# A change to a kernel

A Trainium2 kernel in raw Bass. Each change is traced through the code before it is run; then its result is given, and at the end why.

## The kernel

This version passes the check below. Parts that the changes do not touch are left out, as marked.

~~~python
import concourse.bass as bass
from concourse import mybir
from contextlib import ExitStack
def gnn_two_layers(nc, x, src_t, dst_t, etype_t, weight_t, dst_c, edge_cols,
                   we1, be1, we2, be2, wn1, bn1, wn2, bn2, w_rel, b_rel, out):
    f32, bf16, i32, u32 = mybir.dt.float32, mybir.dt.bfloat16, mybir.dt.int32, mybir.dt.uint32
    ALU, ACT, AX = mybir.AluOpType, mybir.ActivationFunctionType, mybir.AxisListType
    ds = bass.ds
    P = 128
    NPAD, D = x.shape
    TPG = 7
    NG = NPAD // (P * TPG)
    NTILE = NG * TPG
    TC = 4
    CH = TC * P
    NCH = src_t.shape[1] // TC
    NROW = dst_c.shape[0]
    NPAIR = NCH // 2
    SL = 4
    W = 32
    EA = edge_cols.shape[1] // 2
    H1 = we2.shape[0]
    H2 = wn2.shape[0]
    QR = H1 + H2
    R = w_rel.shape[0]
    RANGE_AT = 4
    MAXPASS = (NPAD + W - 1) // W
    TOP = NPAD - W
    KEY = W + 2
    EPS = 1e-5
    SUP = 16
    NSUP = NCH // SUP
    FED_ROWS = P // SUP
    FED_AT = 13
    NQ = (NCH + SL - 1) // SL
    assert NG % 2 == 0 and NCH % 2 == 0 and NCH > 2 * SL and TC * H1 == P and 2 * H2 == P and 2 * EA == P and 3 * W <= P
    assert NQ % 2 == 0 and W == 32
    QP = max(q for q in range(1, P + 1) if NROW % q == 0)
    QC = NROW // QP
    p_tab = nc.dram_tensor("p_tab", [NPAD, H1], f32).ap()
    qr_tab = nc.dram_tensor("qr_tab", [NPAD, QR], f32).ap()
    h_tab = nc.dram_tensor("h_tab", [NPAD, D], f32).ap()
    base_d = nc.dram_tensor("base_d", [QP, QC], f32).ap()
    range_d = nc.dram_tensor("range_d", [QP, QC], f32).ap()
    ctx = ExitStack()
    with ctx:
        def sb(name, shape, dt=f32):
            return ctx.enter_context(nc.sbuf_tensor(name, shape, dt))
        def sem(name):
            return ctx.enter_context(nc.semaphore(name))
        def slot_sems(name, n=SL):
            return [sem(f"{name}{k}") for k in range(n)]
        w_node = sb("w_node", [P, P])
# ... lines 54 to 65 left out
        ident = sb("ident", [P, P])
# ... lines 67 to 82 left out
        base_i = sb("base_i", [P, NROW], i32)
# ... lines 84 to 91 left out
        PQ = 4
        assert QC * CH + NROW + 2 * TPG * P <= 2 * NCH * TC and 2 * TPG * P <= SL * TC * D
        pqr_late = late[:, QC * CH + NROW:QC * CH + NROW + 2 * TPG * P]
        HB = 4
# ... lines 96 to 104 left out
        def in_shared(n):
            nonlocal taken
            taken += n
            return shared[:, taken - n:taken]
        ea = [in_shared(TC * EA) for s in range(SL)]
        prow = [in_shared(TC * H1).rearrange("p (t o) -> p t o", o=H1) for s in range(SL)]
# ... lines 111 to 116 left out
        RW = R * W
        hot_rel = [shared[:, k * TC * RW:(k + 1) * TC * RW].rearrange("p (t n) -> p t n", n=RW) for k in range(2)]
        rel_sums = [h[k].rearrange("p j d -> p (j d)")[:, 0:2 * RW].rearrange("p (r c n) -> p r c n", r=R, c=2) for k in range(2)]
        et_w = [sb(f"et_w{s}", [P, TC, R]) for s in range(SL)]
        w_sums = [sb(f"w_sums{k}", [R, 2, W]) for k in range(2)]
        offset = [sb(f"offset{k}", [P, 2 * TC]) for k in range(2)]
        key = [sb(f"key{k}", [P, 2 * TC]) for k in range(2)]
        idx = [sb(f"idx{k}", [P, SL * TC], i32) for k in range(2)]
        qr_f = [sb(f"qr_f{s}", [3 * W, QR]) for s in range(SL)]
        qr_w = [sb(f"qr_w{s}", [3 * W, QR], bf16) for s in range(SL)]
        hot = [sb(f"hot{s}", [P, TC, W]) for s in range(SL)]
        hotT = [sb(f"hotT{s}", [3 * W, CH], bf16) for s in range(2)]
        h1_sb = sb("h1_sb", [P, P])
        h2_sb = sb("h2_sb", [P, 2 * P])
        tile_sums = sb("tile_sums", [P, D])
        fed_rows = h[2][:, 0:4, :].rearrange("p (k f) d -> p k f d", f=2)
        fed_ids = [h[3].rearrange("p j d -> p (j d)")[0:1, 2 * k * P:2 * (k + 1) * P].bitcast(i32) for k in range(2)]
        bank = [ctx.enter_context(nc.psum_tensor(f"bank{k}", [P, 512], f32)) for k in range(8)]
        ps_h1, ps_msg1, ps_h2, ps_msg2, ps_tiles, ps_agg = bank[0:6]
# ... lines 136 to 164 left out
        pass_step = sem("pass_step")
        idx_landed, ea_landed = slot_sems("idx_landed", 2), slot_sems("ea_landed")
        qr_landed, prow_landed = slot_sems("qr_landed"), slot_sems("prow_landed")
        dst_wide_landed = slot_sems("dst_wide_landed")
        h1_summed, h2_summed, hot_built = slot_sems("h1_summed"), slot_sems("h2_summed"), slot_sems("hot_built")
        split_hi, split_lo = slot_sems("split_hi"), slot_sems("split_lo")
        split_res, split_mid = sem("split_res"), sem("split_mid")
        msg1_summed, msg2_summed = sem("msg1_summed"), sem("msg2_summed")
        tiles_summed, chunk_summed = sem("tiles_summed"), sem("chunk_summed")
        h1_done, msg1_done, h2_done = sem("h1_done"), sem("msg1_done"), sem("h2_done")
        msg2_biased, msg2_done = sem("msg2_biased"), sem("msg2_done")
        tiles_copied, agg_added = sem("tiles_copied"), sem("agg_added")
        idx1_landed, rows_landed = slot_sems("idx1_landed", 2), slot_sems("rows_landed")
# ... lines 178 to 189 left out
        N_NODE_CONST = len(w_node_parts)
# ... lines 191 to 202 left out
        N_CONST = len(edge_consts)
        assert N_CONST <= 3 * (NG - 2)
        HALVES = ((0, 4), (4, TPG))
        SLOT_USES = [(NCH - s + SL - 1) // SL for s in range(SL)]
        HALF_USES = [(NPAIR + 1) // 2, NPAIR // 2]
        class Chunk:
            def __init__(self, m, quad, u):
                self.m, self.slot, q = m, u % SL, quad + u // SL
                self.quad = q
                self.i = q * SL + self.slot
                self.turn = m * SLOT_USES[self.slot] + q
                self.n = m * NCH + self.i
        class Pair:
            def __init__(self, m, quad, u):
                quad, self.half = quad + u // 2, u % 2
                self.chunks = [Chunk(m, quad, 2 * self.half + k) for k in range(2)]
                self.turn = m * HALF_USES[self.half] + quad
                self.other_turn = m * HALF_USES[1 - self.half] + quad + self.half
                self.n = m * NPAIR + 2 * quad + self.half
                self.m, self.quad = m, quad
                self.tiles = ds((quad * SL + 2 * self.half) * TC, 2 * TC)
        def paired(m_, eng, step):
            L = (NPAIR - 2) // 2
            at = lambda i, quad=0: Pair(m_, quad + i // 2, i % 2)
            step(at(0), None, at(1))
            with eng.Fori(0, L) as quad:
                for i in range(1, 3):
                    step(at(i, quad), at(i - 1, quad), at(i + 1, quad))
            for i in range(2 * L + 1, NPAIR):
                step(at(i), at(i - 1), at(i + 1) if i + 1 < NPAIR else None)
            step(None, at(NPAIR - 1), None)
        def group(t, g, n=1):
            return t[:, g * TPG:(g + n) * TPG, :]
        def banks_of(k, n):
            return bank[2 * (k % n)], bank[2 * (k % n) + 1]
        def tiles_of(ps, n):
            return ps[:, 0:n * P].rearrange("p (j d) -> p j d", d=P)
        def wait_if(eng, semaphore, count):
            if count > 0:
                eng.wait_ge(semaphore, count)
        def all_chunks(eng, m, step):
            with eng.Fori(0, NCH // SL) as quad:
                for u in range(SL):
                    step(Chunk(m, quad, u))
            for u in range(NCH % SL):
                step(Chunk(m, NCH // SL, u))
        def all_quads(eng, m, step):
            with eng.Fori(0, NQ // 2 - 1) as two:
                for k in range(2):
                    for u in range(SL):
                        step(Chunk(m, two * 2 + k, u), k, m * (NQ // 2) + two)
            for k in range(2):
                for u in range(min(SL, NCH - (NQ - 2 + k) * SL)):
                    step(Chunk(m, NQ - 2 + k, u), k, m * (NQ // 2) + (NQ // 2 - 1))
        assert NSUP % 2 == 0 and NCH == NSUP * SUP + FED_AT + 1 and 2 * SUP % (2 * SL) == 0
        LONE_USES = [NSUP // 2 + 1, NSUP // 2]
        class Lone:
            def __init__(self, m, two, half):
                self.m, self.half = m, half
                self.k = two * 2 + half
                self.turn = m * LONE_USES[half] + two
                self.ids_turn = m * (NSUP + 1) + self.k
        def superchunks(eng, m, step):
            with eng.Fori(0, NSUP // 2) as two:
                for half in range(2):
                    for u in range(SUP):
                        quad = (half * SUP + u) // SL
                        step(Chunk(m, two * (2 * SUP // SL) + quad, u % SL), u, quad % 2,
                             m * (NQ // 2) + two * (SUP // SL) + quad // 2, Lone(m, two, half), Lone(m, two + half, 1 - half))
            for u in range(NCH - NSUP * SUP):
                quad = NSUP * SUP // SL + u // SL
                step(Chunk(m, quad, u % SL), u, quad % 2, m * (NQ // 2) + quad // 2, Lone(m, NSUP // 2, 0), None)
        def tiles_gathered(c, u, lone):
            if c.slot != FED_AT % SL:
                return TC * c.turn + TC
            return (c.m * (TC * SLOT_USES[c.slot] - 2 * (NSUP + 1)) + lone.k * (TC * SUP // SL - 2)
                    + (TC * (u // SL + 1) - 2 * (u >= FED_AT)))
        def feed(eng, f, lone, piece, landed):
            _, at = nc.values_load_multi_w_load_instructions(
                fed_ids[lone.half][0:1, f * P + piece * FED_ROWS:f * P + (piece + 1) * FED_ROWS], engines=(eng.engine,),
                min_val=0, max_val=NPAD - 1, skip_runtime_bounds_check_because="a source node's number is below the number of nodes")
            for k, row in enumerate(at):
                p = piece * FED_ROWS + k
                eng.dma_start(fed_rows[p:p + 1, lone.half, f, :], h_tab[ds(row, 1), :]).then_inc(landed[lone.half], 16)
        def feed_step(eng, f, lead, u, lone, after, landed):
            first = FED_AT - lead - SUP + 1
            if u - first < SUP:
                feed(eng, f, lone, u - first, landed)
            elif after:
                if u == first + SUP:
                    eng.wait_ge(fed_ids_landed, 16 * after.ids_turn + 16)
                    hold(eng)
                feed(eng, f, after, u - first - SUP, landed)
        def feed_first(eng, f, lead, m, landed):
            eng.wait_ge(fed_ids_landed, 16 * Lone(m, 0, 0).ids_turn + 16)
            hold(eng)
            for piece in range(SUP - 1 - FED_AT + lead):
                feed(eng, f, Lone(m, 0, 0), piece, landed)
        def quads_after_first(eng, m, step):
            for k in range(2):
                for u in range(SL):
                    step(Chunk(m, k, u), k, k > 0)
            with eng.Fori(1, NQ // 2 - 1) as two:
                for k in range(2):
                    for u in range(SL):
                        step(Chunk(m, two * 2 + k, u), k, True)
            for k in range(2):
                for u in range(min(SL, NCH - (NQ - 2 + k) * SL)):
                    step(Chunk(m, NQ - 2 + k, u), k, True)
        def pipelined(m_, eng, step):
            L = (NCH - 3) // SL
            assert 2 + SL * L + 2 < NCH
            at = lambda i, quad=0: Chunk(m_, quad + i // SL, i % SL) if not isinstance(quad, int) or i < NCH else None
            step(at(0), None, None, at(1), at(2), at(3))
            step(at(1), at(0), None, at(2), at(3), at(4))
            with eng.Fori(0, L) as quad:
                for i in range(2, SL + 2):
                    step(*(at(k, quad) for k in (i, i - 1, i - 2, i + 1, i + 2, i + 3)))
            for i in range(2 + SL * L, NCH):
                step(*(at(k) for k in (i, i - 1, i - 2, i + 1, i + 2, i + 3)))
            step(None, at(NCH - 1), at(NCH - 2), None, None, None)
            step(None, None, at(NCH - 1), None, None, None)
        def all_free(eng, *semaphores):
            for semaphore in semaphores:
                eng.nop(nofuse=True).then_inc(semaphore, 1)
        def hold(eng):
            eng.nop(nofuse=True)
        def number_of_passes(eng):
            eng.wait_ge(passes_set, 1)
            return eng.value_load(passes_i[0:1, 0:1], min_val=1, max_val=MAXPASS)
        def window_start(eng, c):
            return eng.value_load(base_i[0:1, ds(c.i, 1)], min_val=0, max_val=TOP)
        def node_rows(t, group, n=1):
            return t[ds(group * (TPG * P), n * TPG * P), :].rearrange("(j p) d -> p j d", p=P)
        def wide(ap, n):
            p, a = ap.shape
            return ap.rearrange("p (a b) -> p a b", b=1).broadcast_to([p, a, n])
        def tiled(ap, n):
            p, a = ap.shape
            return ap.rearrange("p (b a) -> p b a", b=1).broadcast_to([p, n, a])
        @block.sync
        def _(sp):
            def load_x(g):
                sp.dma_start(group(res, g), node_rows(x, g)).then_inc(x_landed[g], 16)
            def load_idx(quad, k, landed):
                if isinstance(quad, int) and quad == NQ - 1:
                    n = NCH * TC - quad * SL * TC
                else:
                    n = SL * TC
                sp.dma_start(idx[k][:, 0:n], src_t[:, ds(quad * (SL * TC), n)]).then_inc(landed[k], 16)
            for g in range(2):
                load_x(g)
            for there, source in w_node_parts:
                sp.dma_start(there, source).then_inc(node_consts_landed, 16)
            for g in range(2, 5):
                load_x(g)
            sp.dma_start(dst_rows[:, :, :], dst_c.rearrange("(q k) e -> q k e", q=QP)).then_inc(dst_landed, 16)
            for g in range(5, NG):
                load_x(g)
            load_idx(0, 0, idx_landed)
            load_idx(1, 1, idx_landed)
            sp.dma_start(dst_f[:, :].bitcast(i32), dst_t).then_inc(dstf_landed, 16)
            sp.wait_ge(zeroed, 5)
            for g in range(NG):
                sp.wait_ge(pqr_copied, 2 * g + 2)
                sp.dma_start(node_rows(p_tab, g), pqr[g % PQ][:, :, 0:H1]).then_inc(p_stored[g % PQ], 16)
                sp.dma_start(node_rows(qr_tab, g), pqr[g % PQ][:, :, H1:P]).then_inc(p_stored[g % PQ], 16)
                if g == RANGE_AT - 2:
                    sp.wait_ge(range_set, 3)
# ... lines 372 to 377 left out
                for there, source in edge_consts[3 * g:3 * g + 3]:
                    sp.dma_start(there, source).then_inc(consts_landed, 16)
            passes = number_of_passes(sp)
            def tables_stored(eng):
                for k in range(PQ):
                    eng.wait_ge(p_stored[k], 32 * ((NG - k + PQ - 1) // PQ))
            def layer0_pass(m):
                sp.wait_ge(pass_ready, m + 1)
                hold(sp)
                def step(c, k, later):
                    s = c.slot
                    sp.wait_ge(h1_summed[s], c.turn + 1)
                    hold(sp)
                    sp.dma_start(ea[s][:, :], edge_cols[ds(c.i, 1), :, :].rearrange("c p n -> (c p) n")).then_inc(ea_landed[s], 16)
                    sp.wait_ge(hot_built[s], c.turn + 1)
                    hold(sp)
                    sp.dma_start(dst_wide[s], dst_c[ds(c.i, 1), :].rearrange("c e -> (c e)").partition_broadcast(3 * W))\
                      .then_inc(dst_wide_landed[s], 16)
                    if s == SL - 1 and later:
                        load_idx(c.quad + 1, 1 - k, idx_landed)
                    start = window_start(sp, c)
                    sp.wait_ge(split_hi[s], c.turn + 1)
                    hold(sp)
                    sp.dma_start(qr_f[s][:, :], qr_tab[ds(start, W), :].rearrange("(a w) o -> a w o", a=1).broadcast_to([3, W, QR]))\
                      .then_inc(qr_landed[s], 16)
                quads_after_first(sp, m, step)
                for s in range(SL):
                    sp.wait_ge(h1_summed[s], m * SLOT_USES[s] + SLOT_USES[s] + 1)
                    hold(sp)
                load_idx(0, 0, idx_landed)
                load_idx(1, 1, idx_landed)
            tables_stored(sp)
            with sp.Fori(0, passes) as m:
                layer0_pass(m)
            for k in range(2):
                sp.wait_ge(idx_landed[k], passes * (16 * NQ // 2) + 16)
                hold(sp)
            load_idx(0, 0, idx1_landed)
            sp.dma_start(et_key.bitcast(i32), etype_t).then_inc(ids_landed, 16)
            sp.dma_start(w_f, weight_t).then_inc(weight_landed, 16)
            for g in range(NG):
                sp.wait_ge(h_done, NG + g + 1)
                sp.dma_start(node_rows(h_tab, g), h[g % HB]).then_inc(h_stored[g % HB], 16)
            passes = number_of_passes(sp)
            passes = number_of_passes(sp)
            def load_ids(lone):
                sp.dma_start(fed_ids[lone.half], src_t[:, ds((lone.k * SUP + FED_AT) * TC, 2)].rearrange("p o -> o p"),
                             allow_slow_non_contiguous=True).then_inc(fed_ids_landed, 16)
            def layer1_pass(m):
                def step(c, u, k, two, lone, after):
                    if c.slot == 1 and not (after is None and u > NCH - NSUP * SUP - SL):
                        sp.wait_ge(rows_landed[0], 16 * TC * c.turn + 16 * TC)
                        hold(sp)
                        load_idx(c.quad + 1, 1 - k, idx1_landed)
                    if u == 5 and after:
                        load_ids(after)
                    feed_step(sp, 0, 0, u, lone, after, sp_row_landed)
# ... lines 435 to 453 left out
        def _(pool):
# ... lines 455 to 461 left out
            for k in range(3):
                pool.wait_ge(ramps_set, k + 2)
                pool.iota(row_i[k * W:(k + 1) * W, :], [[0, 1]], base=0, channel_multiplier=1).then_inc(ramps_set, 1)
            pool.wait_ge(ramps_set, 5)
            pool.memset(ident[:, :], 0.0).then_inc(ident_set, 1)
            pool.wait_ge(ident_set, 1)
            pool.affine_select(out=ident[:, :], in_=ident[:, :], compare_op=ALU.not_equal, fill=1.0, base=0,
                               pattern=[[-1, P]], channel_multiplier=1).then_inc(ident_set, 1)
            def gather(c, k, two, table, rows_of, used, idx_there, landed, tiles=range(TC)):
                s = c.slot
                pool.wait_ge(used[s], c.turn + 1)
                hold(pool)
                pool.wait_ge(idx_there[k], 16 * two + 16)
                hold(pool)
                for t in tiles:
                    pool.indirect_dma_start(
                        out=rows_of[s][:, t, :], out_offset=None, in_=table,
                        in_offset=bass.IndirectOffsetOnAxis(ap=idx[k][:, s * TC + t:s * TC + t + 1], axis=0),
                    ).then_inc(landed[s], 16)
            passes = number_of_passes(pool)
            for k in range(PQ):
                pool.wait_ge(p_stored[k], 32 * ((NG - k + PQ - 1) // PQ))
            with pool.Fori(0, passes) as m:
                all_quads(pool, m, lambda c, k, two: gather(c, k, two, p_tab, prow, h1_summed, idx_landed, prow_landed))
            for g in range(NG):
                pool.wait_ge(agg_transposed, 2 * g + 2)
                pool.memset(agg[:, g * TPG * P:(g + 1) * TPG * P], 0.0).then_inc(agg_cleared, 1)
            for k in range(HB):
                pool.wait_ge(h_stored[k], 16 * ((NG - k + HB - 1) // HB))
            passes = number_of_passes(pool)
            def step1(c, u, k, two, lone, after):
                gather(c, k, two, h_tab, rows, scattered, idx1_landed, rows_landed, range(2 if u == FED_AT else 0, TC))
            with pool.Fori(0, passes) as m:
                superchunks(pool, m, step1)
        @block.scalar
        def _(act):
            all_free(act, *sums_copied, *split_hi)
            def std_of(n, g):
                act.wait_ge(aggr_done, n + 1)
                act.activation(std[:, g * TPG:(g + 1) * TPG], mv[:, g * TPG:(g + 1) * TPG, 1], ACT.Sqrt, bias=eps_col[:, 0:1])\
                   .then_inc(std_done, 1)
            def normalise(n, g):
                act.wait_ge(shift_done, n + 1)
                for j in range(TPG):
                    at = g * TPG + j
                    ins = act.activation(h[g % HB][:, j, :], res[:, at, :], ACT.Relu, bias=shift[:, at:at + 1],
                                         scale=rstd[:, at:at + 1])
                ins.then_inc(h_done, 1)
            def copy_hT(g):
                for a, (t0, t1) in enumerate(HALVES):
                    act.wait_ge(h_transposed, 2 * g + a + 1)
                    act.activation(agg[:, (g * TPG + t0) * P:(g * TPG + t1) * P], banks_of(2 * g, 4)[a][:, 0:(t1 - t0) * P], ACT.Copy)\
                       .then_inc(hT_copied, 1)
# ... lines 515 to 529 left out
            def split_first(c):
                s = c.slot
                act.wait_ge(qr_landed[s], 16 * c.turn + 16)
                act.activation(ps_split[s], qr_f[s][0:2 * W, :], ACT.Copy)
                act.activation(qr_w[s][:, :], qr_f[s][:, :], ACT.Copy).then_inc(split_hi[s], 1)
            def split_second(c):
                act.wait_ge(split_res, c.n + 1)
                act.activation(qr_w[c.slot][0:2 * W, :], ps_split[c.slot], ACT.Copy).then_inc(split_mid, 1)
            def relu_h2(c):
                act.wait_ge(h2_summed[c.slot], c.turn + 2)
                act.activation(h2_sb[:, :], ps_h2[:, 0:2 * P], ACT.Relu, bias=bn1_col[:, 0:1]).then_inc(h2_done, 1)
            def copy_tile_sums(c):
                act.wait_ge(tiles_summed, c.n + 1)
                act.activation(tile_sums[:, :], ps_tiles[:, 0:D], ACT.Copy).then_inc(tiles_copied, 1)
            def relu_msg1(c):
                act.wait_ge(msg1_summed, c.n + 1)
                act.activation(msg1_sb[:, :], ps_msg1[:, :], ACT.Relu, bias=be2_col[:, 0:1]).then_inc(msg1_done, 1)
            def relu_msg2(c):
                act.wait_ge(msg2_biased, c.n + 1)
                act.activation(msg2_sb[:, :], msg2_sb[:, :], ACT.Relu).then_inc(msg2_done, 1)
            act.wait_ge(consts_landed, 16 * N_CONST)
            passes = number_of_passes(act)
            def step(c, before, before2, after, after2, after3):
                if before:
                    relu_h2(before)
                if before2:
                    copy_tile_sums(before2)
                if c:
                    relu_msg1(c)
                if before:
                    relu_msg2(before)
                if after2:
                    split_second(after2)
                if after3:
                    split_first(after3)
# ... lines 565 to 570 left out
            act.wait_ge(ids_landed, 16)
            act.activation(et_key, et_key.bitcast(i32), ACT.Copy, scale=float(KEY), bias=1.0).then_inc(edges_set, 1)
            def copy_mid(g):
                t0, t1 = HALVES[1]
                act.wait_ge(agg_transposed, 2 * g + 2)
                act.activation(group(res, g)[:, t0:t1, :], tiles_of(banks_of(g, 3)[1], t1 - t0), ACT.Copy).then_inc(mid_copied, 1)
# ... lines 577 to 586 left out
            def copy_sums(c, u, k, two, lone, after):
                half, k = c.slot // 2, c.slot % 2
                if k == 0:
                    act.wait_ge(projected[half], c.m * HALF_USES[half] + c.quad + 1)
                act.wait_ge(scattered[c.slot], c.turn + 2)
                act.activation(rel_sums[half][:, :, k, :], bank[c.slot][:, 0:RW].rearrange("p (r n) -> p r n", n=W), ACT.Copy)
                act.activation(w_sums[half][:, k, :], bank[c.slot][0:R, RW:RW + W], ACT.Copy).then_inc(sums_copied[c.slot], 1)
                feed_step(act, 1, 2, u, lone, after, act_row_landed)
# ... lines 595 to 600 left out
        def _(dve):
            all_free(dve, agg_added, *hot_built, *pair_added)
            def statistics(n, g):
                for j in range(TPG):
                    ins = dve.bn_stats(stats[:, g % 2, j, :], res[:, g * TPG + j, :])
                ins.then_inc(stats_done, 1)
                dve.wait_ge(stats_done, n + 1)
                for j in range(TPG):
                    ins = dve.bn_aggr(mv[:, g * TPG + j, :], stats[:, g % 2, j, :])
                ins.then_inc(aggr_done, 1)
            def scales(n, g):
                there = slice(g * TPG, (g + 1) * TPG)
                dve.wait_ge(std_done, n + 1)
                dve.reciprocal(rstd[:, there], std[:, there]).then_inc(rstd_done, 1)
                dve.wait_ge(rstd_done, n + 1)
                dve.scalar_tensor_tensor(out=shift[:, there], in0=mv[:, there, 0], scalar=-1.0, in1=rstd[:, there],
                                         op0=ALU.mult, op1=ALU.mult).then_inc(shift_done, 1)
            def copy_pqr(g):
                if g >= PQ:
                    dve.wait_ge(p_stored[g % PQ], 32 * (g // PQ))
                for a, (t0, t1) in enumerate(HALVES):
                    dve.wait_ge(pqr_ready, 2 * g + a + 1)
                    dve.tensor_copy(pqr[g % PQ][:, t0:t1, :], tiles_of(banks_of(2 * g + 1, 4)[a], t1 - t0)).then_inc(pqr_copied, 1)
            def least_and_range():
                dve.wait_ge(dst_landed, 16)
                dve.tensor_reduce(least[:, :], dst_rows[:, :, :].bitcast(u32), AX.X, ALU.min).then_inc(range_set, 1)
                dve.tensor_reduce(most[:, :], dst_rows[:, :, :], AX.X, ALU.max).then_inc(range_set, 1)
                dve.wait_ge(range_set, 2)
                dve.tensor_tensor(most[:, :], most[:, :], least[:, :], ALU.subtract).then_inc(range_set, 1)
            def ramps():
                dve.wait_ge(ramps_set, 5)
                dve.tensor_copy(iota_key[:, :, :], iota_key_i[:, :, :])
                dve.tensor_copy(iota_f[:, :], iota_i[:, :])
                dve.tensor_copy(row_f[:, :], row_i[:, :]).then_inc(prep_step, 1)
                dve.wait_ge(ident_set, 2)
                dve.tensor_tensor(fold_tiles[:, :], ident[:, 0:W], ident[:, W:2 * W], ALU.add).then_inc(fold_step, 1)
                for t in range(2, TC):
                    dve.wait_ge(fold_step, t - 1)
                    dve.tensor_tensor(fold_tiles[:, :], fold_tiles[:, :], ident[:, t * W:(t + 1) * W], ALU.add).then_inc(fold_step, 1)
            def first_windows():
                dve.tensor_scalar_min(base_c[:, :], base0[:, :], float(TOP)).then_inc(pass_step, 1)
                dve.wait_ge(pass_step, 1)
                dve.tensor_copy(base_i[:, :], base_c[:, :]).then_inc(pass_ready, 1)
            def count_passes():
                dve.wait_ge(range_back, 32)
                dve.tensor_reduce(range_max[:, :], range_row[:, :], AX.X, ALU.max).then_inc(range_step, 1)
                dve.wait_ge(range_step, 1)
                dve.tensor_copy(range_i[:, 0:1], range_max[:, :]).then_inc(range_step, 1)
                dve.wait_ge(range_step, 2)
                dve.tensor_single_scalar(range_i[:, 1:2], range_i[:, 0:1], 5, ALU.logical_shift_right).then_inc(range_step, 1)
                dve.wait_ge(range_step, 3)
                dve.tensor_scalar_add(passes_i[:, :], range_i[:, 1:2], 1).then_inc(passes_set, 1)
# ... lines 653 to 667 left out
            def set_windows(m, step, ready, steps):
                dve.tensor_scalar_add(base_f[:, :], base_f[:, :], float(W)).then_inc(step, 1)
                dve.wait_ge(step, steps + 1)
                dve.tensor_scalar_min(base_c[:, :], base_f[:, :], float(TOP)).then_inc(step, 1)
                dve.wait_ge(step, steps + 2)
                dve.tensor_copy(base_i[:, :], base_c[:, :]).then_inc(ready, 1)
            def match_window(c):
                return dve.scalar_tensor_tensor(
                    out=hot[c.slot][:, :, :], in0=tiled(ps_iota, TC), scalar=base_c[:, ds(c.i, 1)],
                    in1=wide(dst_f[:, ds(c.i * TC, TC)], W), op0=ALU.add, op1=ALU.is_equal)
# ... lines 678 to 687 left out
            def build_hot(c):
                s = c.slot
                match_window(c)
                dve.wait_ge(dst_wide_landed[s], 16 * c.turn + 16)
                hold(dve)
                dve.scalar_tensor_tensor(out=hotT[s % 2][:, :], in0=dst_wide[s], scalar=base_c[0:3 * W, ds(c.i, 1)],
                                         in1=ps_row.broadcast_to([3 * W, CH]), op0=ALU.subtract, op1=ALU.is_equal)\
                   .then_inc(hot_built[s], 1)
            def remainder(c, before=None):
                s = c.slot
                dve.wait_ge(split_hi[s], c.turn + 2)
                if before:
                    last_part(before)
                dve.tensor_tensor(ps_split[s], ps_split[s], qr_w[s][0:2 * W, :], ALU.subtract).then_inc(split_res, 1)
            def last_part(c):
                s = c.slot
                dve.wait_ge(split_mid, c.n + 1)
                dve.tensor_tensor(qr_w[s][0:W, :], ps_split[s][0:W, :], qr_w[s][0:W, :], ALU.subtract).then_inc(split_lo[s], 1)
            def relu_h1(c):
                dve.wait_ge(h1_summed[c.slot], c.turn + 2)
                dve.tensor_scalar(h1_sb[:, :], ps_h1[:, 0:P], be1_col[:, 0:1], 0.0, ALU.add, ALU.max).then_inc(h1_done, 1)
            def add_chunk(c):
                start = window_start(dve, c)
                dve.wait_ge(chunk_summed, c.n + 1)
                dve.wait_ge(agg_added, c.n + 1)
                dve.tensor_tensor(agg[:, ds(start, W)], agg[:, ds(start, W)], ps_agg[:, 0:W], ALU.add).then_inc(agg_added, 1)
            def bias_msg2(c):
                dve.wait_ge(msg2_summed, c.n + 1)
                dve.tensor_tensor(msg2_sb[:, :], ps_msg2[:, :], bn2_rep[:, :], ALU.add).then_inc(msg2_biased, 1)
            def step(c, before, before2, after, after2, after3):
                if c:
                    relu_h1(c)
                if after2:
                    remainder(after2, after)
                elif after:
                    last_part(after)
                if after:
                    build_hot(after)
                if before2:
                    add_chunk(before2)
                if before:
                    bias_msg2(before)
# ... lines 730 to 737 left out
            def add_mid(g):
                t0, t1 = HALVES[0]
                there = group(res, g)[:, t0:t1, :]
                dve.wait_ge(agg_transposed, 2 * g + 1)
                dve.tensor_tensor(there, there, tiles_of(banks_of(g, 3)[0], t1 - t0), ALU.add).then_inc(mid_added, 1)
# ... lines 743 to 785 left out
            def add_pair(p):
                for n, c in enumerate(p.chunks):
                    start = window_start(dve, c)
                    dve.wait_ge(projected[p.half], p.turn + 2)
                    if n == 0:
                        dve.wait_ge(pair_added[p.half], p.turn + 1)
                        dve.wait_ge(pair_added[1 - p.half], p.other_turn + 1)
                    else:
                        dve.wait_ge(half_added, p.n + 1)
                    dve.tensor_tensor(agg[:, ds(start, W)], agg[:, ds(start, W)], bank[4 + p.half][:, n * W:(n + 1) * W],
                                      ALU.add).then_inc(pair_added[p.half] if n else half_added, 1)
            def step1(pair, before, after):
                if after:
                    build_hot1(after)
                if before:
                    add_pair(before)
# ... lines 802 to 814 left out
        def _(pe):
            all_free(pe, *h1_summed, *h2_summed, *scattered, *projected)
            pe.wait_ge(ident_set, 2)
            def transpose_h(g):
                pe.wait_ge(h_done, g + 1)
                wait_if(pe, hT_copied, 2 * (g - 1))
                for a, (t0, t1) in enumerate(HALVES):
                    for j in range(t0, t1):
                        ins = pe.transpose(banks_of(2 * g, 4)[a][:, (j - t0) * P:(j - t0 + 1) * P], h[g % HB][:, j, :], ident[:, :])
                    ins.then_inc(h_transposed, 1)
            def project_nodes(g):
                wait_if(pe, pqr_copied, 2 * (g - 1))
                for a, (t0, t1) in enumerate(HALVES):
                    pe.wait_ge(hT_copied, 2 * g + a + 1)
                    for j in range(t0, t1):
                        ins = pe.matmul(banks_of(2 * g + 1, 4)[a][:, (j - t0) * P:(j - t0 + 1) * P],
                                        agg[:, (g * TPG + j) * P:(g * TPG + j + 1) * P], w_node[:, :], start=True, stop=True)
                    ins.then_inc(pqr_ready, 1)
            pe.wait_ge(node_consts_landed, 16 * N_NODE_CONST)
            for g in range(NG + 1):
                if g < NG:
                    transpose_h(g)
                if g >= 1:
                    project_nodes(g - 1)
            pe.wait_ge(pqr_copied, 2 * NG)
            pe.wait_ge(consts_landed, 16 * N_CONST)
            pe.wait_ge(fold_step, TC - 1)
            def sum_h1(c):
                s = c.slot
                pe.wait_ge(ea_landed[s], 16 * c.turn + 16)
                for q in range(2):
                    pe.matmul(ps_h1[:, 0:P], w1_pair[:, q, :], ea[s][:, q * P:(q + 1) * P], start=(q == 0), stop=False)
                pe.wait_ge(split_lo[s], c.turn + 1)
                pe.wait_ge(hot_built[s], c.turn + 2)
                for t in range(TC):
                    pe.matmul(ps_h1[t * H1:(t + 1) * H1, 0:P], qr_w[s][:, 0:H1], hotT[s % 2][:, t * P:(t + 1) * P],
                              start=False, stop=False)
                pe.wait_ge(prow_landed[s], 16 * TC * c.turn + 16 * TC)
                pe.matmul(ps_h1[:, 0:P], prow[s][:, :, :].rearrange("p t o -> p (t o)"), ident[:, :], start=False, stop=True)\
                  .then_inc(h1_summed[s], 1)
            def sum_msg1(c):
                pe.wait_ge(h1_done, c.n + 1)
                for t in range(TC):
                    ins = pe.matmul(ps_msg1[:, t * P:(t + 1) * P], w2_tile[:, t, :], h1_sb[:, :], start=True, stop=True)
                ins.then_inc(msg1_summed, 1)
            def sum_h2(c):
                s = c.slot
                pe.wait_ge(msg1_done, c.n + 1)
                for a in range(2):
                    there = ps_h2[a * H2:(a + 1) * H2, 0:2 * P]
                    cols = slice(a * 2 * P, (a + 1) * 2 * P)
                    pe.matmul(there, wn1_msg[:, :], msg1_sb[:, cols], start=True, stop=False)
                    ins = pe.matmul(there, qr_w[s][:, H1:QR], hotT[s % 2][:, cols], start=False, stop=True)
                ins.then_inc(h2_summed[s], 1)
            def sum_msg2(c):
                pe.wait_ge(h2_done, c.n + 1)
                for t in range(TC):
                    a, b = t // 2, t % 2
                    ins = pe.matmul(ps_msg2[:, t * P:(t + 1) * P], h2_sb[:, b * P:(b + 1) * P], wn2_half[:, a, :],
                                    start=True, stop=True)
                ins.then_inc(msg2_summed, 1)
            def sum_tiles(c):
                pe.wait_ge(msg2_done, c.n + 1)
                for t in range(TC):
                    ins = pe.matmul(ps_tiles[t * W:(t + 1) * W, 0:D], hot[c.slot][:, t, :], msg2_sb[:, t * P:(t + 1) * P],
                                    start=True, stop=True)
                ins.then_inc(tiles_summed, 1)
            def sum_chunk(c):
                pe.wait_ge(tiles_copied, c.n + 1)
                pe.wait_ge(agg_added, c.n + 1)
                pe.matmul(ps_agg[:, 0:W], tile_sums[:, :], fold_tiles[:, :], start=True, stop=True).then_inc(chunk_summed, 1)
            passes = number_of_passes(pe)
            def step(c, before, before2, after, after2, after3):
                if before:
                    sum_h2(before)
                if c:
                    sum_h1(c)
                if before2:
                    sum_tiles(before2)
                if c:
                    sum_msg1(c)
                if before2:
                    sum_chunk(before2)
                if before:
                    sum_msg2(before)
            with pe.Fori(0, passes) as m:
                pipelined(m, pe, step)
            pe.wait_ge(agg_added, passes * NCH + 1)
            for g in range(NG):
                (t0, t1), (t2, t3) = HALVES
# ... lines 905 to 907 left out
                for j in range(t0, t1):
                    at = (g * TPG + j) * P
                    ins = pe.transpose(first[:, (j - t0) * P:(j - t0 + 1) * P], agg[:, at:at + P], ident[:, :])
                ins.then_inc(agg_transposed, 1)
                pe.matmul(second[:, 0:(t3 - t2) * P], ident[:, :], group(res, g)[:, t2:t3, :].rearrange("p j d -> p (j d)"),
                          start=True, stop=False)
# ... lines 914 to 933 left out
            def project(p):
                for c in p.chunks:
                    pe.wait_ge(sums_copied[c.slot], c.turn + 2)
                pe.wait_ge(pair_added[p.half], p.turn + 1)
                there = bank[4 + p.half][:, 0:2 * W]
                for r in range(R):
                    pe.matmul(there, w_rel_sb[:, r, :], rel_sums[p.half][:, r, :, :].rearrange("p c n -> p (c n)"),
                              start=(r == 0), stop=False)
                pe.matmul(there, b_rel_sb[:, :], w_sums[p.half][:, :, :].rearrange("p c n -> p (c n)"), start=False, stop=True)\
                  .then_inc(projected[p.half], 1)
            def step1(pair, before, u, lone):
                if pair:
                    for k, c in enumerate(pair.chunks):
                        scatter(c, u + k, lone)
                if before:
                    project(before)
            PAIRS = SUP // 2
# ... lines 951 to 970 left out
def kernel(x, src, dst, edge_attr_64, edge_type_8, edge_weight1, L0_gnn_We1, L0_gnn_be1, L0_gnn_We2, L0_gnn_be2,
# ... lines 972 to 976 left out
    nodes, width = x.shape
    edges = src.shape[0]
    group, chunk, tiles, block = 2 * 7 * 128, 512, 4, 2 * 512
# ... lines 980 to 982 left out
    def padded(a, n, value=0):
        a = np.asarray(a)
        return np.concatenate([a, np.full((n,) + a.shape[1:], value, a.dtype)])
    def by_partition(a):
        return np.ascontiguousarray(a.reshape(n_chunks, chunk // tiles, tiles).transpose(1, 0, 2).reshape(chunk // tiles, -1))
    def tile_major(a):
        return a.reshape(n_chunks, chunk // tiles, tiles).transpose(0, 2, 1).reshape(n_chunks, chunk)
    def edge_columns(a):
        a = a.reshape(n_chunks, chunk // tiles, 2, 2, a.shape[1])
        return a.transpose(0, 3, 4, 2, 1).reshape(n_chunks, 2 * a.shape[-1], 2 * chunk // tiles)
# ... lines 993 to 1007 left out
    args = [nc.dram_tensor(k, a.shape, mybir.dt.from_np(a.dtype), kind="ExternalInput").ap() for k, a in arrays.items()]
    args.append(nc.dram_tensor("out_x", [nodes + n_pad, width], mybir.dt.float32, kind="ExternalOutput").ap())
# ... lines 1010 to 1013 left out
~~~

## The check

Each version is built for the chip and then run in the instruction-level simulator with its race detector on. The run must end, and the outputs must be finite and agree with the reference within bounds. A version can fail by a data race, a semaphore race, a deadlock, NaN or inf, wrong values, a read of memory that it has not written, or a refusal by the build. The simulator fills memory that was never written with NaN and refuses most reads of bytes that still belong to an earlier tile.

## Change 1, to the kernel above

~~~diff
--- before.py
+++ after.py
@@ -32,6 +32,10 @@
     NSUP = NCH // SUP
     FED_ROWS = P // SUP
     FED_AT = 13
+    LONG = 32
+    NLONG = (NCH - 2) // LONG
+    FED_P = 1
+    PIECE = 4
     NQ = (NCH + SL - 1) // SL
     assert NG % 2 == 0 and NCH % 2 == 0 and NCH > 2 * SL and TC * H1 == P and 2 * H2 == P and 2 * EA == P and 3 * W <= P
     assert NQ % 2 == 0 and W == 32
@@ -123,6 +127,8 @@
         key = [sb(f"key{k}", [P, 2 * TC]) for k in range(2)]
         idx = [sb(f"idx{k}", [P, SL * TC], i32) for k in range(2)]
         qr_f = [sb(f"qr_f{s}", [3 * W, QR]) for s in range(SL)]
+        fed_p = sb("fed_p", [P, FED_P, H1])
+        fed_p_ids = [sb(f"fed_p_ids{f}", [1, P], i32) for f in range(FED_P)]
         qr_w = [sb(f"qr_w{s}", [3 * W, QR], bf16) for s in range(SL)]
         hot = [sb(f"hot{s}", [P, TC, W]) for s in range(SL)]
         hotT = [sb(f"hotT{s}", [3 * W, CH], bf16) for s in range(2)]
@@ -168,6 +174,7 @@
         dst_wide_landed = slot_sems("dst_wide_landed")
         h1_summed, h2_summed, hot_built = slot_sems("h1_summed"), slot_sems("h2_summed"), slot_sems("hot_built")
         split_hi, split_lo = slot_sems("split_hi"), slot_sems("split_lo")
+        fed_p_ids_landed, fed_p_landed = slot_sems("fed_p_ids_landed", FED_P), slot_sems("fed_p_landed", FED_P)
         split_res, split_mid = sem("split_res"), sem("split_mid")
         msg1_summed, msg2_summed = sem("msg1_summed"), sem("msg2_summed")
         tiles_summed, chunk_summed = sem("tiles_summed"), sem("chunk_summed")
@@ -298,30 +305,57 @@
             hold(eng)
             for piece in range(SUP - 1 - FED_AT + lead):
                 feed(eng, f, Lone(m, 0, 0), piece, landed)
-        def quads_after_first(eng, m, step):
-            for k in range(2):
-                for u in range(SL):
-                    step(Chunk(m, k, u), k, k > 0)
-            with eng.Fori(1, NQ // 2 - 1) as two:
-                for k in range(2):
-                    for u in range(SL):
-                        step(Chunk(m, two * 2 + k, u), k, True)
-            for k in range(2):
-                for u in range(min(SL, NCH - (NQ - 2 + k) * SL)):
-                    step(Chunk(m, NQ - 2 + k, u), k, True)
+        assert LONG % (2 * SL) == 0
+        class Long:
+            def __init__(self, m, long, i, tail=False):
+                self.i, self.long, self.turn = i, long, m * NLONG + long
+                self.feeds = 2 <= i and not tail
+                self.fed = self.feeds and i == LONG + 1
+                less = FED_P if i % SL == 1 else 0
+                fed_chunks = NLONG if tail else int(i >= LONG + 1)
+                self.tiles = (m * (TC * SLOT_USES[i % SL] - less * NLONG) + long * (TC * LONG // SL - less)
+                              + (TC * (i // SL + 1) - less * fed_chunks))
+        def chunk_of(m, at):
+            return Chunk(m, at.long * (LONG // SL) + at.i // SL, at.i % SL)
+        def longs(eng, m, step):
+            for i in range(2):
+                step(Long(m, 0, i))
+            with eng.Fori(0, NLONG) as long:
+                for i in range(2, LONG + 2):
+                    step(Long(m, long, i))
+            for i in range(2 + LONG * NLONG, NCH):
+                step(Long(m, 0, i, tail=True))
         def pipelined(m_, eng, step):
-            L = (NCH - 3) // SL
-            assert 2 + SL * L + 2 < NCH
-            at = lambda i, quad=0: Chunk(m_, quad + i // SL, i % SL) if not isinstance(quad, int) or i < NCH else None
-            step(at(0), None, None, at(1), at(2), at(3))
-            step(at(1), at(0), None, at(2), at(3), at(4))
-            with eng.Fori(0, L) as quad:
-                for i in range(2, SL + 2):
-                    step(*(at(k, quad) for k in (i, i - 1, i - 2, i + 1, i + 2, i + 3)))
-            for i in range(2 + SL * L, NCH):
-                step(*(at(k) for k in (i, i - 1, i - 2, i + 1, i + 2, i + 3)))
-            step(None, at(NCH - 1), at(NCH - 2), None, None, None)
-            step(None, None, at(NCH - 1), None, None, None)
+            at = lambda i, long=0: Chunk(m_, long * (LONG // SL) + i // SL, i % SL) if not isinstance(long, int) or i < NCH else None
+            def run(i, place, long=0):
+                step(*(at(k, long) for k in (i, i - 1, i - 2, i + 1, i + 2, i + 3)), place)
+            first = lambda i: Long(m_, 0, i)
+            step(at(0), None, None, at(1), at(2), at(3), first(0))
+            step(at(1), at(0), None, at(2), at(3), at(4), first(1))
+            with eng.Fori(0, NLONG) as long:
+                for i in range(2, LONG + 2):
+                    run(i, Long(m_, long, i), long)
+            for i in range(2 + LONG * NLONG, NCH):
+                run(i, Long(m_, 0, i, tail=True))
+            step(None, at(NCH - 1), at(NCH - 2), None, None, None, None)
+            step(None, None, at(NCH - 1), None, None, None, None)
+        def pieces_fed_at(at, first, last):
+            extra = [first + 7 * (k + 1) for k in range(P // PIECE - (last + 1 - first))]
+            if not at.feeds or not first <= at.i <= last:
+                return range(0)
+            n = at.i - first + sum(e < at.i for e in extra)
+            return range(n, n + 1 + (at.i in extra))
+        def load_p_ids(eng, f, at):
+            eng.dma_start(fed_p_ids[f][0:1, :], src_t[:, ds((at.long * LONG + LONG + 1) * TC + f, 1)].rearrange("p o -> o p"),
+                          allow_slow_non_contiguous=True).then_inc(fed_p_ids_landed[f], 16)
+        def p_row_numbers(eng, f, piece):
+            return nc.values_load_multi_w_load_instructions(
+                fed_p_ids[f][0:1, piece * PIECE:(piece + 1) * PIECE], engines=(eng.engine,), min_val=0, max_val=NPAD - 1,
+                skip_runtime_bounds_check_because="a source node's number is below the number of nodes")[1]
+        def feed_p(eng, f, piece, numbers):
+            for k, row in enumerate(numbers):
+                p = piece * PIECE + k
+                eng.dma_start(fed_p[p:p + 1, f, :], p_tab[ds(row, 1), :]).then_inc(fed_p_landed[f], 16)
         def all_free(eng, *semaphores):
             for semaphore in semaphores:
                 eng.nop(nofuse=True).then_inc(semaphore, 1)
@@ -360,7 +394,6 @@
             for g in range(5, NG):
                 load_x(g)
             load_idx(0, 0, idx_landed)
-            load_idx(1, 1, idx_landed)
             sp.dma_start(dst_f[:, :].bitcast(i32), dst_t).then_inc(dstf_landed, 16)
             sp.wait_ge(zeroed, 5)
             for g in range(NG):
@@ -384,7 +417,13 @@
             def layer0_pass(m):
                 sp.wait_ge(pass_ready, m + 1)
                 hold(sp)
-                def step(c, k, later):
+                starts = []
+                def load_starts(quad, first):
+                    _, starts[first:] = nc.values_load_multi_w_load_instructions(
+                        base_i[0:1, ds(quad * SL + first, SL - first)], engines=(sp.engine,), min_val=0, max_val=TOP,
+                        skip_runtime_bounds_check_because="VectorE clips a window's first node to 0 and TOP")
+                def step(at):
+                    c = chunk_of(m, at)
                     s = c.slot
                     sp.wait_ge(h1_summed[s], c.turn + 1)
                     hold(sp)
@@ -393,25 +432,33 @@
                     hold(sp)
                     sp.dma_start(dst_wide[s], dst_c[ds(c.i, 1), :].rearrange("c e -> (c e)").partition_broadcast(3 * W))\
                       .then_inc(dst_wide_landed[s], 16)
-                    if s == SL - 1 and later:
-                        load_idx(c.quad + 1, 1 - k, idx_landed)
-                    start = window_start(sp, c)
+                    if at.i == 2 or s == 0:
+                        load_starts(c.quad, s)
+                    if s == 2 and at.i < NCH - SL:
+                        sp.wait_ge(prow_landed[0], 16 * TC * c.turn + 16 * TC)
+                        hold(sp)
+                        load_idx(c.quad + 1, 1 - at.i // SL % 2, idx_landed)
                     sp.wait_ge(split_hi[s], c.turn + 1)
                     hold(sp)
-                    sp.dma_start(qr_f[s][:, :], qr_tab[ds(start, W), :].rearrange("(a w) o -> a w o", a=1).broadcast_to([3, W, QR]))\
+                    sp.dma_start(qr_f[s][:, :], qr_tab[ds(starts[s], W), :].rearrange("(a w) o -> a w o", a=1).broadcast_to([3, W, QR]))\
                       .then_inc(qr_landed[s], 16)
-                quads_after_first(sp, m, step)
+                    if at.feeds and at.i == 2:
+                        load_p_ids(sp, 0, at)
+                    if at.feeds and at.i == SL + 1:
+                        sp.wait_ge(fed_p_ids_landed[0], 16 * at.turn + 16)
+                        hold(sp)
+                    for piece in pieces_fed_at(at, SL + 1, LONG + 1):
+                        feed_p(sp, 0, piece, p_row_numbers(sp, 0, piece))
+                longs(sp, m, step)
                 for s in range(SL):
                     sp.wait_ge(h1_summed[s], m * SLOT_USES[s] + SLOT_USES[s] + 1)
                     hold(sp)
                 load_idx(0, 0, idx_landed)
-                load_idx(1, 1, idx_landed)
             tables_stored(sp)
             with sp.Fori(0, passes) as m:
                 layer0_pass(m)
-            for k in range(2):
-                sp.wait_ge(idx_landed[k], passes * (16 * NQ // 2) + 16)
-                hold(sp)
+            sp.wait_ge(idx_landed[0], passes * (16 * NQ // 2) + 16)
+            hold(sp)
             load_idx(0, 0, idx1_landed)
             sp.dma_start(et_key.bitcast(i32), etype_t).then_inc(ids_landed, 16)
             sp.dma_start(w_f, weight_t).then_inc(weight_landed, 16)
@@ -482,7 +529,11 @@
             for k in range(PQ):
                 pool.wait_ge(p_stored[k], 32 * ((NG - k + PQ - 1) // PQ))
             with pool.Fori(0, passes) as m:
-                all_quads(pool, m, lambda c, k, two: gather(c, k, two, p_tab, prow, h1_summed, idx_landed, prow_landed))
+                def step0(at):
+                    two = m * (NQ // 2) + at.long * (LONG // (2 * SL)) + at.i // (2 * SL)
+                    gather(chunk_of(m, at), at.i // SL % 2, two, p_tab, prow, h1_summed, idx_landed, prow_landed,
+                           range(FED_P if at.fed else 0, TC))
+                longs(pool, m, step0)
             for g in range(NG):
                 pool.wait_ge(agg_transposed, 2 * g + 2)
                 pool.memset(agg[:, g * TPG * P:(g + 1) * TPG * P], 0.0).then_inc(agg_cleared, 1)
@@ -549,7 +600,7 @@
                 act.activation(msg2_sb[:, :], msg2_sb[:, :], ACT.Relu).then_inc(msg2_done, 1)
             act.wait_ge(consts_landed, 16 * N_CONST)
             passes = number_of_passes(act)
-            def step(c, before, before2, after, after2, after3):
+            def step(c, before, before2, after, after2, after3, at):
                 if before:
                     relu_h2(before)
                 if before2:
@@ -714,7 +765,7 @@
             def bias_msg2(c):
                 dve.wait_ge(msg2_summed, c.n + 1)
                 dve.tensor_tensor(msg2_sb[:, :], ps_msg2[:, :], bn2_rep[:, :], ALU.add).then_inc(msg2_biased, 1)
-            def step(c, before, before2, after, after2, after3):
+            def step(c, before, before2, after, after2, after3, at):
                 if c:
                     relu_h1(c)
                 if after2:
@@ -839,7 +890,7 @@
             pe.wait_ge(pqr_copied, 2 * NG)
             pe.wait_ge(consts_landed, 16 * N_CONST)
             pe.wait_ge(fold_step, TC - 1)
-            def sum_h1(c):
+            def sum_h1(c, at):
                 s = c.slot
                 pe.wait_ge(ea_landed[s], 16 * c.turn + 16)
                 for q in range(2):
@@ -849,9 +900,16 @@
                 for t in range(TC):
                     pe.matmul(ps_h1[t * H1:(t + 1) * H1, 0:P], qr_w[s][:, 0:H1], hotT[s % 2][:, t * P:(t + 1) * P],
                               start=False, stop=False)
-                pe.wait_ge(prow_landed[s], 16 * TC * c.turn + 16 * TC)
-                pe.matmul(ps_h1[:, 0:P], prow[s][:, :, :].rearrange("p t o -> p (t o)"), ident[:, :], start=False, stop=True)\
-                  .then_inc(h1_summed[s], 1)
+                pe.wait_ge(prow_landed[s], 16 * at.tiles)
+                if at.fed:
+                    for f in range(FED_P):
+                        pe.wait_ge(fed_p_landed[f], 16 * P * at.turn + 16 * P)
+                        pe.matmul(ps_h1[f * H1:(f + 1) * H1, 0:P], fed_p[:, f, :], ident[:, :], start=False, stop=True)
+                    for t in range(FED_P, TC):
+                        ins = pe.matmul(ps_h1[t * H1:(t + 1) * H1, 0:P], prow[s][:, t, :], ident[:, :], start=False, stop=True)
+                else:
+                    ins = pe.matmul(ps_h1[:, 0:P], prow[s][:, :, :].rearrange("p t o -> p (t o)"), ident[:, :], start=False, stop=True)
+                ins.then_inc(h1_summed[s], 1)
             def sum_msg1(c):
                 pe.wait_ge(h1_done, c.n + 1)
                 for t in range(TC):
@@ -884,11 +942,11 @@
                 pe.wait_ge(agg_added, c.n + 1)
                 pe.matmul(ps_agg[:, 0:W], tile_sums[:, :], fold_tiles[:, :], start=True, stop=True).then_inc(chunk_summed, 1)
             passes = number_of_passes(pe)
-            def step(c, before, before2, after, after2, after3):
+            def step(c, before, before2, after, after2, after3, at):
                 if before:
                     sum_h2(before)
                 if c:
-                    sum_h1(c)
+                    sum_h1(c, at)
                 if before2:
                     sum_tiles(before2)
                 if c:
~~~

### Trace

1. Hunks in order.
- Constants: LONG=32, NLONG=(NCH-2)//32, FED_P=1, PIECE=4.
- SBUF: `fed_p` [128,1,32] f32 and `fed_p_ids0` [1,128] i32, about 640 bytes per partition.
- Semaphores: `fed_p_ids_landed`, `fed_p_landed`, one each.
- `quads_after_first` goes; `Long`, `chunk_of`, `longs`, a new `pipelined` and the feeding helpers come.
- SP: both `load_idx(1, 1, idx_landed)` calls go (prologue and pass end). In the pass, `window_start` becomes `load_starts`, the next index load moves from slot 3 to slot 2 with a new wait and a new bound, and `load_p_ids`/`feed_p` are added. The final wait covers `idx_landed[0]` only.
- Pool: layer 0 gathers walk `longs`, and tile 0 is skipped for the fed chunk.
- ACT, DVE: `step` takes an extra `at`.
- PE: `sum_h1` waits by `at.tiles` and has a split form for the fed chunk.

2. Sizes. `assert ... NCH == NSUP * SUP + FED_AT + 1` with NSUP even gives NCH = 32a+14, where a = NSUP/2. NLONG = (32a+12)//32 = a. NQ = (32a+17)//4 = 8a+4, which is even. SLOT_USES are 8a+4, 8a+4, 8a+3, 8a+3. The walk is chunks 0 and 1, then a trips of i=2..33, then a tail of i=32a+2..32a+13. In all 2+32a+12 = 32a+14 chunks, each once.

3. Does `pipelined` look past the end? In the last trip, long=a-1 and i=33, so after3 is 32(a-1)+36 = 32a+4, below NCH. Tail indices are Python ints and become None at NCH. No overrun.

4. Piece schedule. `pieces_fed_at(at, 5, 33)`: 29 steps and extra=[12,19,26]. At i=5, piece 0; at i=12, n=7 gives pieces 7 and 8; at i=13, n=8+1=9; at i=33, n=28+3=31. All 32 pieces appear, 4 rows each, 128 rows. PE waits `16 * P * at.turn + 16 * P`, exactly 128 DMAs per turn. The counts match.

5. Can `feed_p` overwrite `fed_p` before PE has read it? In trip k, SP at i=5 (slot 1) first waits `h1_summed[s], c.turn + 1`, meaning the preceding slot-1 chunk is summed. That chunk is i=1 of this trip, the same chunk as i=33 of the trip before, which is the one that reads `fed_p`. Its final matmul carries the increment and matmuls complete in order. Ordered.

6. Row numbers. `load_p_ids` at i=2 reads src_t column (long*32+33)*4, tile 0 of the fed chunk. The first use at i=5 follows `fed_p_ids_landed[0], 16 * at.turn + 16`. The number reads of the preceding trip are SP's own, ahead of the DMA and of several waits.

7. `at.tiles` for slot 1. Trip 0, i=33: 4*9-1 = 35; chunks 1,5,...,29 give 8*4=32 and chunk 33 gives 3, total 35. Trip 1, i=5: (32-1)+8 = 39 = 35+4. Tail i=32a+5: 4*(8a+2)-a, all a fed chunks subtracted. Other slots have less=0. Agrees with what Pool issues.

8. Fed matmuls: output partitions 0-31 from `fed_p[:, 0, :]`, and t*32.. for the other tiles, 128 columns, fp32, start=False over bits set by the first two matmuls on `ps_h1`. SBUF operands, PSUM output; legal, and the bank is the same as before.

9. Window starts. `load_starts` runs at each slot 0 and at i=2 of a trip, so `starts[2:]` is refreshed on the back edge. At the tail's first step, `starts[2]` comes from the load at i=32 of the last trip, quad 8(a-1)+8 = 8a, the right quad. For the last quad, the read covers columns 32a+12 to 32a+15 of `base_i`, which has NROW columns. NROW is set in the left-out part of `kernel`; whether it is at least 32a+16 is not shown, so this stays open and is not counted.

10. The early index load. At quad q, slot 2, SP waits `prow_landed[0], 16 * TC * c.turn + 16 * TC`, then overwrites the buffer of quad q-1. In pass 0 the slot-2 turn is q, so chunk (q,0) has been gathered, and Pool issued (q-1,3) before it. Layer 1 uses the same shape through `rows_landed[0]`. In pass m≥1, however, c.turn uses SLOT_USES[2]=8a+3 while slot 0 counts by 8a+4, so the wait asks only for (q-1,0) when m=1. Nothing then orders the index read of (q-1,3) before the overwrite: SP has seen only slot 2 of quad q-1 summed. This is a possible data race if the inputs need two passes, a number not visible here.

11. Is every quad's index block loaded? Quad 0 by the prologue. Quad q+1 at quad q, slot 2, under `if s == 2 and at.i < NCH - SL:`. In trips, at.i is 2,6,...,30, all below the bound: quads 0..8a-1 load blocks 1..8a. In the tail, `Long(m, 0, i, tail=True)` makes at.i absolute, and slot 2 falls at 32a+2, 32a+6 and 32a+10. The bound is 32a+14-4 = 32a+10. 32a+2 loads block 8a+1; 32a+6 loads block 8a+2; 32a+10 < 32a+10 is false. Block 8a+3 = NQ-1 is not loaded.

12. Is that block needed? Chunks 32a+12 and 32a+13 are quad 8a+3, and `longs` includes both. Pool gathers them with k = (8a+3)%2 = 1 and two = m*(NQ//2) + (32a+12)//8 = 4a+1 for m=0. The wait is `pool.wait_ge(idx_there[k], 16 * two + 16)` = 16(4a+2).

13. Count of `idx_landed[1]` in pass 0. Loads into buffer 1 come from even q: 0,2,...,8a, which is 4a+1 loads, 16(4a+1). The prologue and pass-end loads into buffer 1 were removed. So the semaphore stops one load short. Concretely with a=24: NCH=782, quads 0..195, the load due at chunk 778 is refused by 778<778, Pool wants 1568 and 97 loads give 1552.

14. Cross-check with buffer 0: one initial, odd q 1..8a+1 gives 4a+1, one at pass end; per pass 4a+2 = NQ/2, matching `passes * (16 * NQ // 2) + 16`. Buffer 1 should by the same measure have NQ/2 = 4a+2 per pass and has 4a+1. Layer 1 excludes only u > 10 in its tail at slot 1, so u=9 does load its last block; layer 0's bound excludes the matching chunk.

15. Could a later SP instruction supply it? After chunk 32a+13, SP waits `h1_summed[s]` for SLOT_USES[s]+1 in every slot. PE increments slot 0 for chunk 32a+12 only after `prow_landed[0]` reaches 16*at.tiles, which needs Pool's stuck gather. SP, PE, DVE and ACT all stop behind Pool.

16. Ranking. The stuck wait comes in pass 0 on every schedule; the race of step 10 would need pass 1, which is never reached. The base_i extent is unseen. The forecast is a hang in the tail of the first layer-0 pass, with Pool waiting on `idx_landed[1]`.

Verdict before the run: it deadlocks (chance of passing: 4 in 100).

### Result

The version deadlocked.

~~~text
DeadlockException: Deadlock detected!
simulate(): machine quiescent with 29 timeline(s) still parked — deadlock:
  Core 0: PE waits for PL, PL waits for SP, SP waits for PE.
  The program has branches, so an instruction said to be still to come may never run.
  Core 0: PE is stuck at I-17890 (Matmult, kernel.py:911)
~~~

## Trying a fix

Steps 11 to 13 found it. "PL waits for SP" is Pool's wait on `idx_landed[1]`; PE's Matmult, `kernel.py:911`, likely follows `prow_landed[0]`. The bound must admit the load at 32a+10. Step 10's slip needs slot 0's turn in the `prow_landed[0]` wait, so both are mended.

~~~diff
--- before.py
+++ after.py
@@ -435,6 +435,6 @@
                     if at.i == 2 or s == 0:
                         load_starts(c.quad, s)
-                    if s == 2 and at.i < NCH - SL:
-                        sp.wait_ge(prow_landed[0], 16 * TC * c.turn + 16 * TC)
+                    if s == 2 and at.i // SL < NQ - 1:
+                        sp.wait_ge(prow_landed[0], 16 * TC * Chunk(m, c.quad, 0).turn + 16 * TC)
                         hold(sp)
                         load_idx(c.quad + 1, 1 - at.i // SL % 2, idx_landed)
~~~

Quad 8a+2 now loads block NQ-1 with the short length that `load_idx` picks for it, so buffer 1 receives 4a+2 loads and Pool's last wait is met. Slot 0's turn makes the overwrite wait right in later passes too and asks only for gathers already reachable. The trips ran without a report; the tail, the pass end and layer 1 are still unproven. The `base_i` extent of step 9 was accepted by the build, so it weighs little. Chance of passing: 87 in 100.

The patched version passed the check.

The run confirms that the last block is loaded and that the tail, the pass end and layer 1 finish; the patched version was not run on a chip. The patch cures the deadlock and gives up no part of the change; in the first pass it adds no order but the `prow_landed[0]` wait that comes with the restored load. The new turn in the `prow_landed[0]` wait changes the count only from the second pass on. No run tested it alone and the number of passes is not printed, so that half is not proven.

## Why change 1 failed

The rule is plain counting from the code: a wait needs as many increments as it asks for. Before the change no bound on the chunk was needed. `quads_after_first` asked for the next block at each slot 3 after quad 0, quad NQ-2 included, and two blocks were loaded ahead. A chip would hang too; the Trainium skill's page on debugging hangs lists unsatisfiable semaphore waits as a cause.

The trace in hindsight. The forecast was right, and steps 11 to 13 decided it.

Step 9 rested on the left-out size behind `base_i`. The patched version keeps that read of the last quad, so the result settles the doubt for this check.

Step 10's possible race was not what the run reported. Before the change the load stood at slot 3, behind the `h1_summed` wait for the preceding slot-3 chunk, which ordered the reads of the old block in all passes. The patched version restores that order by another route: slot 0's turn is m(8a+4)+q, so the wait covers chunk (q,0) in each pass. By the code this closes the gap, but nothing printed shows that a run took two passes.

To carry over. When a prefetch loop is reindexed and an up-front load is removed, count loads against waits per buffer up to the last group, and test the guard at that group's predecessor, above all when the last group is partial. Where a wait uses one slot's semaphore, take the turn of that same slot, since slots may have different numbers of uses per pass.
